# A change to a kernel

A Trainium2 kernel in raw Bass. Each change is traced through the code before it is run; then its result is given, and at the end why.

## The inputs

From the reference program:

~~~python
kernel_name = 'mk_gnn_preln_d4_gnn_r32_5a5eee'
~~~

The reference program's inputs, by name, type and shape:

~~~text
x: float32 [50000, 128]
src: int32 [50000]
dst: int32 [50000]
edge_weight: float32 [50000]
L0_gnn_W1: float32 [128, 128]
L0_gnn_b1: float32 [128]
L0_gnn_W2: float32 [128, 128]
L0_gnn_b2: float32 [128]
L1_gnn_W: float32 [128, 256]
L1_gnn_b: float32 [128]
L2_gnn_W_self1: float32 [128, 256]
L2_gnn_W_neigh1: float32 [128, 256]
L2_gnn_b1: float32 [256]
L2_gnn_W_self2: float32 [256, 128]
L2_gnn_W_neigh2: float32 [256, 128]
L2_gnn_b2: float32 [128]
L3_gnn_We1: float32 [257, 128]
L3_gnn_be1: float32 [128]
L3_gnn_We2: float32 [128, 128]
L3_gnn_be2: float32 [128]
L3_gnn_Wu1: float32 [256, 128]
L3_gnn_bu1: float32 [128]
L3_gnn_Wu2: float32 [128, 128]
L3_gnn_bu2: float32 [128]
L3_gnn_gamma: float32 [128]
L3_gnn_beta: float32 [128]
~~~

## The kernel

This version passes the check below. Parts that the changes do not touch are left out, as marked.

~~~python
from contextlib import ExitStack
import concourse.bass as bass
from concourse import mybir
F32 = mybir.dt.float32
F16 = mybir.dt.float16
I32 = mybir.dt.int32
ALU = mybir.AluOpType
ACT = mybir.ActivationFunctionType
ds = bass.ds
P = 128
NODES = 50000
EDGES = 50000
BLOCKS = 392
# ... lines 14 to 21 stand in the diff
WINS = STEPS // US
CH = 4
# ... lines 24 to 26 left out
Q4 = 4
BC = BLOCKS // Q4
GROUPS = BLOCKS // Q4
TURNS = GROUPS // 2
RING = 32
# ... lines 32 to 40 stand in the diff
    def turn(self, i, per, first=0):
        self.i, self.k, self.per, self.first = i, 0, per, first
# ... lines 43 to 61 left out
    def link(self, ins):
        self.after(self.mark(ins))
def staggered(eng, parts, chain=None, links=0):
    most = max(lag for lag, _ in parts)
    first = max(1, (most + 3) // 2)
    first += (TURNS - first) % 2
    for n in range(2 * first):
        for lag, do in parts:
            if n >= lag:
                do(*divmod(n - lag, 2))
    with eng.Fori(first, TURNS - 1, 2) as i:
        if chain:
            chain.turn(i, 2 * links, first)
        for b in range(4):
            for lag, do in parts:
                back, parity = divmod(b - lag, 2)
                do(i + back, parity)
        if chain:
            chain.over(TURNS)
    for n in range(GROUPS, GROUPS + most):
        for lag, do in parts:
            if n - lag < GROUPS:
                do(*divmod(n - lag, 2))
def program(nc, a, out):
    with ExitStack() as ctx, ExitStack() as early:
        def sb(name, shape, dt=F32):
            return ctx.enter_context(nc.sbuf_tensor(name, shape, dt))
        def tmp(name, shape, dt=F32):
            return early.enter_context(nc.sbuf_tensor(name, shape, dt))
        def sem(name):
            return ctx.enter_context(nc.semaphore(name))
        def pair(name):
            return [sem(f"{name}{k}") for k in range(2)]
        def dram(name, shape, dt=F32):
            return nc.dram_tensor(name, shape, dt).ap()
# ... lines 97 to 103 stand in the diff
        e_d = dram("messages", [(TILES + US) * P, P])
# ... lines 105 to 111 stand in the diff
            return t[:, :].rearrange("p (o d) -> p o d", o=1).broadcast_to([P, Q4, P])
        ident = sb("ident", [P, P])
        lane = sb("lane", [P, P])
        zero_h = sb("zero_h", [P, P], F16)
        srcT = sb("srcT", [P, TILES], I32); dstT = sb("dstT", [P, TILES], I32); ewT = sb("ewT", [P, TILES])
        dstrel = sb("dstrel", [P, STEPS])
# ... lines 118 to 124 stand in the diff
        w31 = sb("w31", [P, 2, 2 * P])
        ws1, wn1 = w31[:, 0, :], w31[:, 1, :]
# ... lines 127 to 134 left out
        XB = sb("XB", [P, 2, W4]); Z = sb("Z", [P, 2, W4]); HO = sb("HO", [P, 2, W4]); HT = sb("HT", [P, 2, W4])
        T12 = sb("T12", [P, 2, 2, W4]); T1 = T12[:, :, 0, :]; T2 = T12[:, :, 1, :]; src2T = sb("src2T", [P, TILES], I32)
        MV = sb("MV", [P, 2, Q4, 2]); ST = sb("ST", [P, 2, Q4, 6]); SC = sb("SC", [P, 2, Q4]); BI = sb("BI", [P, 2, Q4]); SD = sb("SD", [P, 2, Q4]); epsc = sb("epsc", [P, 1])
        src_o = tmp("src_o", [P, TILES], I32); dst_o = tmp("dst_o", [P, TILES], I32); ew_o = tmp("ew_o", [P, TILES])
        iota_i = tmp("iota_i", [P, STEPS], I32); iota_h = tmp("iota_h", [P, BLOCKS], F16)
# ... lines 140 to 146 stand in the diff
        sg_lo = tmp("sg_lo", [P, 4, P], F16)
        steps_c = tmp("steps_c", [P, BLOCKS]); steps_d2 = tmp("steps_d2", [P, BLOCKS]); dmat = tmp("dmat", [P, P])
        mvx = tmp("mvx", [P, BLOCKS, 2])
# ... lines 150 to 160 stand in the diff
        b_row = tmp("b_row", [P, STEPS]); t_bc = tmp("t_bc", [BC, STEPS]); t_cl = tmp("t_cl", [1, STEPS])
        ls_row = tmp("ls_row", [1, TILES]); ls_i = tmp("ls_i", [1, TILES], I32)
# ... lines 163 to 171 left out
        sel = tmp("sel", [BC, 2, STEPS])
        wl = tmp("wl", [P, 2 * P]); we2 = tmp("we2", [P, P]); we2T = tmp("we2T", [P, P]); be2col = tmp("be2col", [P, 1])
        ones = tmp("ones", [P, P]); zero = tmp("zero", [P, P])
        iota_f = tmp("iota_f", [P, STEPS]); nsrc = tmp("nsrc", [P, BLOCKS]); tab_q = tmp("tab_q", [1, WINS, STEPW], I32)
# ... lines 176 to 184 left out
        ps = [banks[:, k * W4:(k + 1) * W4] for k in range(8)]
# ... lines 186 to 191 left out
        s_cd = sem("count_diag"); s_cr = sem("count_rows"); s_pr = sem("precedence"); s_ro = sem("rank_sums")
# ... lines 193 to 196 left out
        s_rank = sem("rank_products"); s_rr = sem("rank_reads"); s_pack = pair("rows_packed")
        s_scat = pair("rows_placed"); s_el = sem("sorted_loaded"); s_ec = sem("sorted_cast")
        s_et = sem("sorted_turned"); s_er = sem("sorted_read"); s_sel = sem("tile_masks"); s_selm = sem("tile_products")
# ... lines 200 to 202 left out
        chunk_in = [sem(f"chunk_gathered{k}") for k in range(RING // GC)]
# ... lines 204 to 208 left out
        s_mma = sem("hidden_products"); s_hid = sem("hidden_made"); s_fin = sem("output_made")
# ... lines 210 to 221 stand in the diff
        def turns(d, w, i=0):
            return i * TURN[w][min(d, 6)] + TURNS * sum(TURN[w][:d])
# ... lines 224 to 226 left out
        def settled(eng, d):
            for what, sems in (("st", st), ("sv", sv), ("sh", sh)):
# ... lines 229 to 231 left out
        def entries(eng, table, n, most):
            return [nc.s_assert_within(v, 0, most, skip_runtime_bounds_check_because=why) for v in
                    nc.values_load_multi_w_load_instructions(table, engines=[eng.engine], min_val=0, max_val=most,
                                                             skip_runtime_bounds_check_because=why)[1]]
# ... lines 236 to 238 left out
        def Z4(i, b):
            k = i % 2
            return H[:, :, :, :].rearrange("p k b d -> p (k b d)")[:, ds(k * (2 * W4) + b * W4, W4)]
        def half_of(d, b, k):
# ... lines 243 to 250 stand in the diff
        @block.sync
        def _(sp):
# ... lines 253 to 279 left out
            for dst_, src_ in loads:
                sp.dma_start(dst_, src_, allow_slow_non_contiguous=True).then_inc(s_w, 16)
            sp.wait_ge(s_const, 3)
# ... lines 283 to 290 stand in the diff
                return do
            def load0(i, b, free):
# ... lines 293 to 324 stand in the diff
                sp.dma_start(e_in[:, k, :], edges.rearrange("(k t p) f -> k t (p f)", k=Q4, p=P)[k]).then_inc(s_el, 16)
# ... lines 326 to 328 left out
            sp.sem_inc(s_tq, 1)
            def placed(d, table, buf, ready, done):
                def do(i, b):
# ... lines 332 to 339 stand in the diff
                    g = 2 * i + b
                    sp.wait_ge(ready[0], g + (at(d, ready[1]) + 1))
                    stand(sp)
                    sp.dma_start(table[g], Z4(i, b) if buf is H else buf[:, b, :]).then_inc(done[b], 16)
                return do
            def loaded(d, table, buf, free, done):
                def do(i, b):
# ... lines 347 to 349 left out
                    sp.dma_start(buf[:, b, :] if len(buf.shape) == 3 else buf[:, b, 0, :], table[g]).then_inc(done[b], 16)
                return do
            def kept(d, what, sems):
# ... lines 353 to 369 stand in the diff
                           (2, whole_rows(3, states[3], H, (s_var, "var"), sv))])
            def placed5(i, b):
                g = 2 * i + b
                sp.wait_ge(s_t1, g + (at(5, "t1") + 1))
# ... lines 374 to 381 stand in the diff
                           (2, whole_rows(4, states[4], T2, (s_t2, "t2"), sv)), (2, placed(4, tabs[0], T1, (s_t1, "t1"), st))])
            kept(4, "sv", sv)
# ... lines 384 to 389 left out
            sp.wait_ge(win_done, 5 * WINS)
            sp.dma_start(tab_p[:, :, :], steps_d[:, :, :]).then_inc(s_steps, 16)
            def store_edges(i, b):
# ... lines 393 to 395 left out
                sp.dma_start(e_d.rearrange("(c t p) d -> c p t d", t=GC, p=P)[c], q(ES[:, b, :])).then_inc(est[b], 16)
            def load_edges(i, b):
                w = 2 * i + b
                for k in range(2):
                    if isinstance(w, int):
                        sp.wait_ge(est[k], 16 * min((w + 5 - k) // 2, TURNS))
# ... lines 402 to 407 left out
                sp.dma_start(M[:, (2 + b) * US:(3 + b) * US, :], e_d[ds(t0, US * P), :].rearrange("(t p) d -> p t d", p=P)).then_inc(etl[b], 16)
            def late6(i, b):
# ... lines 410 to 412 left out
                sp.dma_start(XB[:, b, :], states[5][g]).then_inc(late[b], 16)
            def load6(i, b):
# ... lines 415 to 418 left out
                sp.dma_start(RB[b], deg_row.rearrange("(g j) p -> g (j p)", j=Q4)[ds(g, 1), :]).then_inc(in_[b], 16)
            def store6(i, b):
# ... lines 421 to 433 stand in the diff
        @block.gpsimd
        def _(pool):
            nc.gpsimd.memset(src_o[:], PAD_NODE).then_inc(s_pad, 1)
            nc.gpsimd.memset(dst_o[:], PAD_NODE).then_inc(s_pad, 1)
            nc.gpsimd.memset(ew_o[:], 0.0).then_inc(s_pad, 1)
            nc.gpsimd.memset(epsc[:], EPS)
            nc.gpsimd.memset(ones[:], 1.0).then_inc(s_const, 1)
            nc.gpsimd.memset(zero[:], 0.0).then_inc(s_const, 1)
            nc.gpsimd.iota(iota_i[:], [[1, STEPS]], base=0, channel_multiplier=0).then_inc(s_const, 1)
# ... lines 443 to 462 left out
            def gather(table, idx, slot, done):
                nc.gpsimd.indirect_dma_start(out=M[:, slot, :], out_offset=None, in_=table,
                                             in_offset=bass.IndirectOffsetOnAxis(ap=idx, axis=0)).then_inc(done, 16)
# ... lines 466 to 537 left out
        def _(act):
            def copy(dst_, src_):
                return nc.scalar.activation(dst_, src_, ACT.Copy)
            def normed(d, src_):
# ... lines 542 to 548 stand in the diff
                    if d == 3:
                        need(act, st[b], turns(3, "st", i))
# ... lines 551 to 582 left out
            def turned_stored(d, table):
                def do(i, b):
# ... lines 585 to 587 left out
                    act.dma_start(table[g], HT[:, b, :]).then_inc(sh[b], 16)
                return do
            def product(d):
                def do(i, b):
                    g = 2 * i + b
                    act.wait_ge(s_mm, g + (at(d, "mm") + 1))
# ... lines 594 to 600 stand in the diff
            def sums(ph):
                def do(i, b):
                    w = 2 * i + b
                    spot = entries(act, tab_a[0:1, ds(w, 1), :].rearrange("o w k -> o (w k)"), 4, AGR * W4)
                    spot[0:2] = [nc.s_assert_within(x, 0, 3 * W4, skip_runtime_bounds_check_because=why) for x in spot[0:2]]
                    act.wait_ge(win_done, w + (WINS * ph + 1))
# ... lines 607 to 610 left out
                    copy(AG[:, ds(spot[2], W4)], banks[:, ds(spot[0], W4)]).then_inc(ev_first, 1)
                    copy(AG[:, ds(spot[3], W4)], banks[:, ds(spot[1], W4)]).then_inc(ev_act, 1)
                return do
            def signs(i, b):
                g = 2 * i + b
                for c in range(CH):
# ... lines 617 to 620 left out
                    nc.scalar.activation(sg_hi[:, c, :], iota_f[:, 0:BLOCKS], ACT.Sign, bias=shi[:, ds(col, 1)]).then_inc(s_sg, 1)
# ... lines 622 to 624 left out
            for t in (nsrc, nsr, ndr):
# ... lines 626 to 643 stand in the diff
            settled(act, 0)
            staggered(act, [(0, sums(0)), (2, turned(1)), (1, normed(1, Z)), (3, product(1))])
# ... lines 646 to 671 left out
            def copied6(i, b):
                g = 2 * i + b
                full_ = min(g + 2, WINS) if isinstance(g, int) else g + 2
                act.wait_ge(ev_act, full_ + WINS * 5)
                need(act, s_tr, g + (at(6, "tr") - 1))
                stand(act)
                copy(T1[:, b, :], held(i, b)).then_inc(s_pre, 1)
# ... lines 679 to 681 left out
        def _(pe):
            mm = nc.tensor.matmul
# ... lines 684 to 687 left out
            nc.tensor.transpose(ps[6][:, 2 * P:3 * P], we2[:, :], ident[:, :]).then_inc(s_wt, 1)
            pe.wait_ge(s_wt, 2)
            mm(ps[7][:, 0:P], we2T[:, :], wu1[:, 1, :], start=True, stop=True)
            mm(ps[7][0:1, P:2 * P], be2col[:, :], wu1[:, 1, :], start=True, stop=True).then_inc(s_wt, 1)
            for k in range(2):
                mm(ps[k][:, 0:BLOCKS], zero_h[:, 0:P], oh_bk[:, 0, :], start=True, stop=False, skip_group_check=True)
            def counted(i, b):
                g = 2 * i + b
                for c in range(CH):
# ... lines 697 to 699 left out
                    mm(ps[0][:, 0:BLOCKS], sg_lo[:, c, :], sg_hi[:, c, :], start=False, stop=False, skip_group_check=True).then_inc(s_hist, 1)
            staggered(pe, [(0, counted)])
            pe.wait_ge(s_const, 8)
# ... lines 703 to 730 stand in the diff
            for t in range(2):
# ... lines 732 to 740 left out
            def ranked(i, b):
                g = 2 * i + b
                for k in range(CH):
                    c = b * CH + k
                    bank = ps[4 + c % 2][:, 0:BLOCKS]
# ... lines 746 to 749 left out
                    mm(bank, upper_h[:, :], oh_bk[:, c, :], start=False, stop=False, skip_group_check=True).then_inc(s_rank, 1)
# ... lines 751 to 807 left out
            def walk(ph):
# ... lines 809 to 815 left out
                def do(i, b):
                    w = 2 * i + b
                    v = nc.values_load_multi_w_load_instructions(
                        tab_p[0:1, ds(w, 1), :].rearrange("o w k -> o (w k)"), engines=[pe.engine], min_val=0, max_val=1 << 28,
                        skip_runtime_bounds_check_because=why)[1]
# ... lines 821 to 865 left out
            def hidden6(i, b):
# ... lines 867 to 875 left out
                mm(ps[5], cm[:, :], RB[b], start=False, stop=True).then_inc(s_mma, 1)
# ... lines 877 to 884 left out
        def _(dve):
            v = nc.vector
            chain = Chain(dve, link_v)
# ... lines 888 to 893 left out
            v.tensor_copy(iota_f[:], iota_i[:]).then_inc(s_cv, 1)
            v.tensor_copy(iota_h[:], iota_i[:, 0:BLOCKS]).then_inc(s_cv, 1)
# ... lines 896 to 899 left out
            v.tensor_tensor(lower_h[:], ones_h[:], upper_h[:], ALU.subtract).then_inc(s_cv, 1)
# ... lines 901 to 910 stand in the diff
            dve.wait_ge(s_w, 16 * (NLOADS - 1))
            dve.sem_inc(s_cv, 1)
# ... lines 913 to 928 left out
            def hist(i, b):
                g = 2 * i + b
                for c in range(CH):
                    col = g * CH + c
                    need(dve, s_hist, col - 3)
                    v.tensor_scalar(oh_lo[:, c, :], iota_h[:, 0:P], dlo[:, ds(col, 1)], None, ALU.is_equal)
# ... lines 935 to 941 stand in the diff
            dve.wait_ge(s_hist, TILES)
            v.tensor_copy(steps_c[:, :], ps[0][:, 0:BLOCKS]).then_inc(s_deg, 1)
            v.tensor_copy(deg[:, :], ps[1][:, 0:BLOCKS]).then_inc(s_deg, 1)
# ... lines 945 to 952 stand in the diff
            v.tensor_tensor(dego[:, 1:BLOCKS], steps_d2[:, 1:BLOCKS], steps_d2[:, 0:BLOCKS - 1], ALU.subtract)
            link(v.tensor_tensor(dego[:, 0:1], steps_d2[:, 0:1], steps_d2[:, BLOCKS - 1:BLOCKS], ALU.add))
            link(v.tensor_scalar(dego[:, :], dego[:, :], 0.25, None, ALU.mult))
            dve.sem_inc(s_deg, 1)
# ... lines 957 to 985 stand in the diff
                v.tensor_scalar(nblk[:, k, :], ones[0:BC, :], blk[:, k:k + 1], float(-P), ALU.mult, ALU.mult)
                last = v.tensor_scalar(perm[:, k, :], iota_f[0:BC, 0:BLOCKS], rho[:, k:k + 1], None, ALU.is_equal)
# ... lines 988 to 990 left out
            link(v.tensor_copy(first[:, :], before_i[:, :]))
# ... lines 992 to 998 stand in the diff
            link(v.tensor_scalar(dclamp[:, :], degr[:, :], 1.0, None, ALU.max))
            v.reciprocal(rdr[:, :], dclamp[:, :])
            dve.wait_ge(s_dgt, 1)
            v.tensor_copy(dgT[:, :], ps[3][0:BC, :]).then_inc(s_dgc, 1)
            def rank_onehot(col, c):
                v.tensor_scalar(oh_bk[:, c % (2 * CH), :], iota_h[:, :], dhi[:, ds(col, 1)], None, ALU.is_equal).then_inc(s_rk, 1)
            dve.wait_ge(s_base, 1)
            rank_onehot(0, 0)
            dve.sem_inc(s_rr, 2)
# ... lines 1008 to 1014 left out
            dve.sem_inc(s_norm, 1)
            def rank(i, b):
                g = 2 * i + b
                for k in range(CH):
# ... lines 1019 to 1021 left out
                    v.tensor_tensor_reduce(junk[:, c % 2, :], ps[4 + c % 2][:, 0:BLOCKS], oh_bk[:, c, :], 1.0, 0.0,
                                           ALU.mult, ALU.add, posf[:, c:c + 1]).then_inc(s_rr, 1)
# ... lines 1024 to 1031 left out
            for kind in range(3):
                lo = 512 * kind if kind < 2 else 0
                for c in range(Q4):
# ... lines 1035 to 1038 left out
                    v.tensor_scalar(ge[:, 0:TABW[kind]], iota_f[0:BC, lo:lo + TABW[kind]], col, None, ALU.is_ge).then_inc(s_ge, 1)
                dve.wait_ge(s_tabm, n)
                got = ps[6 + kind % 2]
# ... lines 1042 to 1087 left out
            for n in range(3 * Q4):
                k, c = divmod(n, Q4)
                part = slice(c * BC, (c + 1) * BC)
# ... lines 1091 to 1095 left out
                    v.tensor_copy(e_dst[:, c, :], field)
                dve.wait_ge(s_et, n + 1)
# ... lines 1098 to 1111 stand in the diff
            dve.wait_ge(s_selm, 2 * Q4)
            link(v.tensor_copy(dstrel[:, 0:512], ps[2][:, 0:512]))
# ... lines 1114 to 1116 left out
            dve.sem_inc(s_rel, 1)
# ... lines 1118 to 1122 left out
            def onehots(ph):
                def do(i, b):
                    w = 2 * i + b
                    need(dve, win_done, w + (WINS * ph - 1))
                    lanes = (lanes_p if ph in (0, 1, 2, 4) else lane[:, :]).rearrange("p (o d) -> p o d", o=1).broadcast_to([P, US, P])
                    ids = dstrel[:, ds(w * US, US)].rearrange("p (s o) -> p s o", o=1).broadcast_to([P, US, P])
                    v.tensor_tensor(OH[:, b * US:(b + 1) * US, :], lanes, ids, ALU.is_equal).then_inc(oh_ready, 1)
                return do
            def summed(ph, g):
                full_ = min(g + 2, WINS) if isinstance(g, int) else g + 2
                dve.wait_ge(ev_act, full_ + WINS * ph)
# ... lines 1134 to 1140 left out
            def pre1(i, b):
                g = 2 * i + b
                summed(0, g)
                need(dve, s_ho, g + (at(1, "ho") - 1))
# ... lines 1145 to 1150 stand in the diff
                def roots(i, b):
                    g = 2 * i + b
# ... lines 1153 to 1155 left out
                def offsets(i, b):
                    chain.after(marks["roots"])
                    v.scalar_tensor_tensor(BI[:, b, :], MV[:, b, :, 0], -1.0, SC[:, b, :], ALU.mult, ALU.mult).then_inc(s_pre, 1)
                def biased(i, b):
                    dve.wait_ge(in_[b], turns(d, "in", i) + TURN["in"][d])
                    marks["biased"] = chain.mark(v.tensor_tensor(q(XB[:, b, :]), q(XB[:, b, :]), four(bias), ALU.add))
                def summed_rows(i, b):
                    g = 2 * i + b
                    summed(d - 1, g)
                    if bias is None:
                        dve.wait_ge(in_[b], turns(d, "in", i) + TURN["in"][d])
# ... lines 1167 to 1171 left out
                    scaled(i, b, col, lambda j: q(XB[:, b, :])[:, j, :], Z4(i, b)).then_inc(s_row, 1)
# ... lines 1173 to 1185 left out
            def added(d, other, done, what):
                def do(i, b):
# ... lines 1188 to 1194 stand in the diff
            settled(dve, 1)
# ... lines 1196 to 1202 left out
            def pre4(i, b):
# ... lines 1204 to 1207 left out
                v.tensor_tensor(q(HO[:, b, :]), q(held(i, b)), by_row, ALU.mult).then_inc(s_pre, 1)
# ... lines 1209 to 1215 stand in the diff
            staggered(dve, [(5, roots), (5, offsets), (4, summed_rows), (4, stats), (4, variances), (0, onehots(4)),
                            (6, added(5, lambda i, b: [four(be1bc)], st, "st"))], chain, 2)
            settled(dve, 5)
            def edges6(i, b):
                c = 2 * i + b
                dve.wait_ge(tiles_ready, c * GC + (TILES * 5 + GC))
# ... lines 1222 to 1226 left out
                v.tensor_tensor(q(ES[:, b, :]), q(ES[:, b, :]), M[:, (2 + b) * GC:(3 + b) * GC, :], ALU.add).then_inc(s_es, 1)
            def updated(i, b):
                g = 2 * i + b
                dve.wait_ge(s_mm, g + (at(6, "mm") + 1))
                link(v.tensor_tensor(q(Z[:, b, :]), q(ps[6 + b]), four(bu2bc), ALU.add))
                spread(6, b, Z[:, b, :]).then_inc(s_var, 1)
            def final(i, b):
# ... lines 1234 to 1236 left out
                dve.wait_ge(late[b], turns(6, "late", i) + 16)
# ... lines 1238 to 1267 left out
~~~

## The check

Each version is built for the chip and then run in the instruction-level simulator with its race detector on. The run must end, and the outputs must be finite and agree with the reference within bounds. A version can fail by a data race, a semaphore race, a deadlock, NaN or inf, wrong values, a read of memory that it has not written, or a refusal by the build. The simulator fills memory that was never written with NaN and refuses most reads of bytes that still belong to an earlier tile. The race detector takes semaphore waits and drains, with what follows from them, as order. Queue order serves between TensorE's matmuls and transposes, except in the row-tile case below; on another engine it does not order a compute instruction's write after an earlier compute instruction's read, whatever the distance. It also counts as data races, when nothing orders them, two engines on one PSUM bank and 32-partition quadrant, reads included; two matmuls from different row tiles of one tiling mode into one bank and quadrant; and two Pool instructions in which different Q7 cores both read or both write the same 16 partitions, the cores being counted from each operand's start partition. A wait on an engine's compute instruction covers its earlier compute instructions. Most reads of SBUF or PSUM bytes last written under another tensor's name are refused, padding included.

## Change 1, to the kernel above

~~~diff
--- before.py
+++ after.py
@@ -14,8 +14,6 @@
 TILES = 392
 NP = BLOCKS * P
 PAD_NODE = NP - 1
-FULL = NODES // P
-REST = NODES - FULL * P
 STEPS = TILES + BLOCKS
 US = 8
 STEPW = 2 * US
@@ -32,9 +30,11 @@
 GC = 4
 AGR = 52
 W4 = Q4 * P
+FULL = NODES // W4
+REST = (NODES - FULL * W4) // Q4
 EPS = 1e-5
 LEADE = 7
-assert STEPS % US == 0 and WINS == GROUPS and TILES == GC * GROUPS and FULL % Q4 == 2
+assert STEPS % US == 0 and WINS == GROUPS and TILES == GC * GROUPS and FULL == GROUPS - 1 and NODES % Q4 == 0
 class Chain:
     def __init__(self, eng, sem):
         self.eng, self.sem, self.done, self.i, self.k, self.per = eng, sem, 0, None, 0, 0
@@ -97,7 +97,6 @@
         edges = dram("edges_by_block", [NP, 4], I32)
         tabs = [dram("table_a", [NP, P]), dram("table_b", [NP, P])]
         pairs = dram("table_pairs", [2 * NP, P])
-        x_rank = dram("x_by_rank", [GROUPS, P, W4])
         states = {d: dram(f"state{d}", [GROUPS, P, W4]) for d in (2, 3, 4, 5)}
         h3_d = dram("h3_turned", [GROUPS, P, W4])
         h5_d = dram("h5_turned", [GROUPS, P, W4])
@@ -105,7 +104,9 @@
         deg_row = dram("deg_row", [BLOCKS, P])
         steps_d = dram("message_steps", [1, WINS, STEPW], I32)
         def rows(t, g):
-            return t.rearrange("(g j p) d -> g p j d", j=Q4, p=P)[g]
+            return t[0:(t.shape[0] // W4) * W4, :].rearrange("(g p j) d -> g p (j d)", j=Q4, p=P)[g]
+        def node_rows(t, r):
+            return t[ds(r, W4), :].rearrange("(p j) d -> p (j d)", j=Q4)
         def q(t):
             return t.rearrange("p (j d) -> p j d", j=Q4)
         def four(t):
@@ -118,7 +119,7 @@
         nsr = sb("nsr", [P, BLOCKS]); ndr = sb("ndr", [P, BLOCKS]); rdr = sb("rdr", [P, BLOCKS])
         tab_p = sb("tab_p", [1, WINS, STEPW], I32)
         tab_a = sb("tab_a", [1, WINS, 4], I32)
-        tab_w = sb("tab_w", [1, GROUPS + 6], I32); tab_s = sb("tab_s", [1, BLOCKS], I32); tab_t0 = sb("tab_t0", [1, WINS + 2], I32)
+        tab_w = sb("tab_w", [1, GROUPS + 6], I32); tab_s = sb("tab_s", [1, GROUPS], I32); tab_t0 = sb("tab_t0", [1, WINS + 2], I32)
         six = [sb(f"six{k}", [P, 8 * GC], I32) for k in range(2)]
         dix = [sb(f"dix{k}", [P, 8 * GC], I32) for k in range(2)]
         w1 = sb("w1", [P, P]); w2 = sb("w2", [P, P]); wlT = sb("wlT", [P, 2, P])
@@ -140,7 +141,7 @@
         upper = tmp("upper", [P, P]); upper_h = tmp("upper_h", [P, P], F16)
         lower_h = tmp("lower_h", [P, P], F16); ones_h = tmp("ones_h", [P, P], F16)
         part_i = tmp("part_i", [P, 1], I32); part_f = tmp("part_f", [P, 1])
-        cut_i = tmp("cut_i", [P, TILES], I32)
+        cut_i = tmp("cut_i", [P, TILES], I32); cut_j = tmp("cut_j", [P, TILES], I32)
         slo = tmp("slo", [P, TILES]); shi = tmp("shi", [P, TILES])
         dlo = tmp("dlo", [P, TILES]); dhi = tmp("dhi", [P, TILES + 1])
         oh_lo = tmp("oh_lo", [P, 4, P], F16); oh_hi = tmp("oh_hi", [P, 4, BLOCKS], F16)
@@ -150,11 +151,11 @@
         oh_bk = tmp("oh_bk", [P, 2 * CH, BLOCKS], F16)
         junk = tmp("junk", [P, 2, BLOCKS])
         deg = tmp("deg", [P, BLOCKS]); dego = tmp("dego", [P, BLOCKS]); degr = tmp("degr", [P, BLOCKS]); dclamp = tmp("dclamp", [P, BLOCKS])
-        cnt = tmp("cnt", [BC, Q4]); cntk = tmp("cntk", [BC, Q4]); big = tmp("big", [BC, 1])
-        pair_in = tmp("pair_in", [BC, Q4, 2]); rho = tmp("rho", [BC, Q4]); before = tmp("before", [BC, Q4])
+        cnt = tmp("cnt", [BC, Q4]); cntk = tmp("cntk", [BC, 1]); big = tmp("big", [BC, 1]); cum = tmp("cum", [BC, Q4]); tile_id = tmp("tile_id", [BC, Q4])
+        pair_in = tmp("pair_in", [BC, 2]); rho = tmp("rho", [BC, Q4]); before = tmp("before", [BC, Q4])
         before_i = tmp("before_i", [BC, Q4], I32); first = tmp("first", [BC, Q4]); start = tmp("start", [BC, Q4])
-        diag = tmp("diag", [BC, Q4, BC]); blk = tmp("blk", [BC, Q4])
-        tri = tmp("tri", [BC, BLOCKS]); prec = tmp("prec", [BC, Q4, BLOCKS]); perm = tmp("perm", [BC, Q4, BLOCKS])
+        diag = tmp("diag", [BC, BC, Q4]); diag1 = tmp("diag1", [BC, BC]); blk = tmp("blk", [BC, Q4])
+        tri = tmp("tri", [BC, BC]); prec = tmp("prec", [BC, BC]); perm = tmp("perm", [BC, Q4, BLOCKS])
         dT = tmp("dT", [BC, 2, W4]); blkrep = tmp("blkrep", [BC, Q4, P]); nblk = tmp("nblk", [BC, Q4, P])
         dgT = tmp("dgT", [BC, W4])
         ge = tmp("ge", [BC, 512])
@@ -210,12 +211,12 @@
         s_row = sem("rows_scaled")
         s_es = sem("edges_summed"); s_gl = sem("messages_made")
         in_ = pair("rows_loaded"); late = pair("late_loaded")
-        st = pair("table_stored"); sv = pair("state_stored"); sh = pair("turned_stored"); sx = pair("x_copied")
+        st = pair("table_stored"); sv = pair("state_stored"); sh = pair("turned_stored")
         est = pair("messages_stored"); etl = pair("messages_loaded")
         ONE = {"pre": [0] + [1] * 6, "var": [1, 0, 1, 1, 0, 1, 1], "sd": [0, 0, 1, 1, 0, 1, 1], "ho": [1, 1, 1, 1, 0, 1, 0], "tr": [1] * 7, "ht": [1] * 7,
                "mm": [1, 1, 1, 0, 1, 1, 1], "t1": [1, 1, 1, 0, 1, 1, 0], "t2": [0, 0, 1, 0, 1, 1, 0],
                "row": [0, 0, 1, 1, 0, 1, 0], "mma": [0, 0, 0, 0, 1, 0, 1], "hid": [0, 0, 0, 0, 1, 0, 1]}
-        TURN = {"in": [64, 0, 32, 16, 16, 16, 32], "late": [0, 0, 0, 0, 16, 0, 16], "st": [16, 64, 64, 64, 64, 64, 64],
+        TURN = {"in": [32, 0, 16, 16, 16, 16, 32], "late": [0, 0, 0, 0, 16, 0, 16], "st": [16] * 7,
                 "sv": [0, 0, 16, 16, 16, 16, 0], "sh": [0, 0, 0, 16, 0, 16, 0]}
         def at(d, w):
             return GROUPS * sum(ONE[w][:d])
@@ -243,8 +244,13 @@
             if d == 4:
                 return [ps[7 - 3 * h].rearrange("p (j k d) -> p j k d", j=2, k=2)[:, :, k, :] for h in range(2)]
             return [banks[:, 5 * W4:7 * W4].rearrange("p (j k d) -> p j k d", j=Q4, k=2)[:, :, k, :]]
-        def parts_of(d, t):
-            return [q(t)[:, 2 * h:2 * h + 2, :] for h in range(2)] if d == 4 else [q(t)]
+        def both(b):
+            return T12[:, b, :, :].rearrange("p k x -> p (k x)")
+        def parts_of(d, b, k):
+            if d == 5:
+                return [both(b).rearrange("p (j k d) -> p j k d", j=Q4, k=2)[:, :, k, :]]
+            t = q(T12[:, b, k, :])
+            return [t[:, 2 * h:2 * h + 2, :] for h in range(2)] if d == 4 else [t]
         block = ctx.enter_context(nc.Block())
         def stand(eng):
             eng.sem_inc(paced, 1)
@@ -283,8 +289,7 @@
             sp.dma_start(e_d[TILES * P:(TILES + US) * P].rearrange("(t p) d -> p t d", p=P),
                          zero[:, :].rearrange("p (t d) -> p t d", t=1).broadcast_to([P, US, P])).then_inc(s_ezero, 16)
             def rest(d):
-                return a["x"][FULL * P:NODES] if d < 6 else out[FULL * P:NODES]
-            x_rows = a["x"][0:(GROUPS - 1) * W4].rearrange("(g j p) d -> g p j d", j=Q4, p=P)
+                return (a["x"] if d < 6 else out)[FULL * W4:NODES].rearrange("(p j) d -> p (j d)", j=Q4)
             def rows_for(free):
                 def do(i, b):
                     load0(i, b, free)
@@ -293,32 +298,20 @@
                 g = 2 * i + b
                 need(sp, free, g - 1)
                 stand(sp)
-                if not isinstance(g, int) or g < GROUPS - 1:
-                    for h in range(2):
-                        sp.dma_start(q(XB[:, b, :])[:, 2 * h:2 * h + 2, :], x_rows[g][:, 2 * h:2 * h + 2, :]).then_inc(in_[b], 16)
+                if isinstance(g, int) and g == FULL:
+                    sp.dma_start(XB[0:REST, b, :], rest(0)).then_inc(in_[b], 16)
                     return
-                r0 = (GROUPS - 1) * W4
-                sp.dma_start(q(XB[:, b, :])[:, 0:2, :], a["x"][r0:r0 + 2 * P].rearrange("(j p) d -> p j d", p=P)).then_inc(in_[b], 16)
-                sp.dma_start(q(XB[:, b, :])[0:REST, 2, :], rest(0)).then_inc(in_[b], 16)
+                sp.dma_start(XB[:, b, :], rows(a["x"], g)).then_inc(in_[b], 16)
             def store0(i, b):
                 sp.wait_ge(s_t1, 2 * i + b + 1)
                 stand(sp)
-                sp.dma_start(rows(tabs[0], 2 * i + b), q(T1[:, b, :])).then_inc(st[b], 16)
-            def spots(g):
-                return entries(sp, tab_s[0:1, ds(g * Q4, Q4)], Q4, (BLOCKS - 1) * P)
+                sp.dma_start(rows(tabs[0], 2 * i + b), T1[:, b, :]).then_inc(st[b], 16)
+            def spot(g, most):
+                return entries(sp, tab_s[0:1, ds(g, 1)], 1, most * W4)[0]
             staggered(sp, [(1, rows_for(s_var))])
             sp.wait_ge(s_dgc, 1)
             sp.dma_start(deg_row.rearrange("(k c) p -> c k p", k=Q4), q(dgT[:, :])).then_inc(s_dr, 16)
-            def by_rank(i, b):
-                g = 2 * i + b
-                for j, r in enumerate(spots(g)):
-                    if isinstance(g, int) and g == GROUPS - 1 and j >= 2:
-                        part = slice((j - 2) * (REST // 2), (j - 1) * (REST // 2))
-                        sp.dma_start(q(x_rank[g])[part, 2, :], rest(2)[part]).then_inc(sx[b], 16)
-                        continue
-                    r = nc.s_assert_within(r, 0, (FULL - 1) * P, skip_runtime_bounds_check_because="the last two ranks are the last two blocks")
-                    sp.dma_start(q(x_rank[g])[:, j, :], a["x"][ds(r, P), :]).then_inc(sx[b], 16)
-            staggered(sp, [(1, store0), (1, by_rank)])
+            staggered(sp, [(1, store0)])
             for k in range(2):
                 sp.wait_ge(s_scat[k], 16 * TILES // 2)
             for k in range(Q4):
@@ -332,8 +325,7 @@
                     g = 2 * i + b
                     sp.wait_ge(ready[0], g + (at(d, ready[1]) + 1))
                     stand(sp)
-                    for j, r in enumerate(spots(g)):
-                        sp.dma_start(table[ds(r, P), :], q(buf[:, b, :])[:, j, :]).then_inc(done[b], 16)
+                    sp.dma_start(node_rows(table, spot(g, FULL)), buf[:, b, :]).then_inc(done[b], 16)
                 return do
             def whole_rows(d, table, buf, ready, done):
                 def do(i, b):
@@ -353,17 +345,14 @@
                 for k in range(2):
                     sp.wait_ge(sems[k], turns(d + 1, what))
             staggered(sp, [(0, placed(1, tabs[1], T1, (s_t1, "t1"), st))])
-            for k in range(2):
-                sp.wait_ge(sx[k], 64 * TURNS)
             def load2(i, b):
                 g = 2 * i + b
                 need(sp, s_row, g + (at(2, "row") - 1))
                 stand(sp)
-                sp.dma_start(XB[:, b, 0:2 * P], x_rank[g][:, 0:2 * P]).then_inc(in_[b], 16)
-                if isinstance(g, int) and g == GROUPS - 1:
-                    sp.dma_start(q(XB[:, b, :])[0:REST, 2, :], rest(2)).then_inc(in_[b], 16)
+                if isinstance(g, int) and g == FULL:
+                    sp.dma_start(XB[0:REST, b, :], rest(2)).then_inc(in_[b], 16)
                     return
-                sp.dma_start(XB[:, b, 2 * P:4 * P], x_rank[g][:, 2 * P:4 * P]).then_inc(in_[b], 16)
+                sp.dma_start(XB[:, b, :], node_rows(a["x"], spot(g, FULL - 1))).then_inc(in_[b], 16)
             staggered(sp, [(1, load2), (5, placed(2, tabs[0], T1, (s_t1, "t1"), st)), (5, whole_rows(2, states[2], T2, (s_t2, "t2"), sv))])
             kept(2, "sv", sv)
             staggered(sp, [(3, placed(3, tabs[1], HO, (s_ho, "ho"), st)), (0, loaded(3, states[2], XB, (s_row, "row"), in_)),
@@ -374,8 +363,7 @@
                 stand(sp)
                 sp.wait_ge(s_t2, g + (at(5, "t2") + 1))
                 stand(sp)
-                for j, r in enumerate(spots(g)):
-                    sp.dma_start(pairs.rearrange("(n k) d -> n k d", k=2)[ds(r, P), :, :], T12[:, b, :, j * P:(j + 1) * P]).then_inc(st[b], 16)
+                sp.dma_start(node_rows(pairs.rearrange("(n k) d -> n (k d)", k=2), spot(g, FULL)), both(b)).then_inc(st[b], 16)
             kept(3, "sv", sv)
             kept(3, "sh", sh)
             staggered(sp, [(0, loaded(4, h3_d, Z, (s_mma, "mma"), in_)), (0, loaded(4, states[3], XB, (s_t2, "t2"), late)),
@@ -421,13 +409,10 @@
                 g = 2 * i + b
                 sp.wait_ge(s_fin, g + 1)
                 stand(sp)
-                for j, r in enumerate(spots(g)):
-                    if isinstance(g, int) and g == GROUPS - 1 and j >= 2:
-                        part = slice((j - 2) * (REST // 2), (j - 1) * (REST // 2))
-                        sp.dma_start(rest(6)[part], q(T2[:, b, :])[part, 2, :]).then_inc(st[b], 16)
-                        continue
-                    r = nc.s_assert_within(r, 0, (FULL - 1) * P, skip_runtime_bounds_check_because="the last two ranks are the last two blocks")
-                    sp.dma_start(out[ds(r, P), :], q(T2[:, b, :])[:, j, :]).then_inc(st[b], 16)
+                if isinstance(g, int) and g == FULL:
+                    sp.dma_start(rest(6), T2[0:REST, b, :]).then_inc(st[b], 16)
+                    return
+                sp.dma_start(node_rows(out, spot(g, FULL - 1)), T2[:, b, :]).then_inc(st[b], 16)
             staggered(sp, [(LEADE + 3, load6), (0, store_edges), (5, load_edges), (LEADE + 5, late6), (LEADE + 7, store6)])
             for k in range(2):
                 sp.wait_ge(st[k], turns(7, "st"))
@@ -542,7 +527,7 @@
                 def do(i, b):
                     g = 2 * i + b
                     if d == 0:
-                        act.wait_ge(in_[b], i * 32 + (TURNS * 32 + 32))
+                        act.wait_ge(in_[b], i * 16 + (TURNS * 16 + 16))
                     else:
                         act.wait_ge(s_pre, g + (at(d, "pre") + 1))
                     need(act, s_tr, g + (at(d, "tr") - 1))
@@ -594,7 +579,7 @@
                     need(act, st[b], turns(d, "st", i))
                     stand(act)
                     from_ = [q(ps[6 + b] if d == 0 else ps[5 + b])] if d < 2 else half_of(d, b, 0)
-                    for part, bank in zip(parts_of(d, T1[:, b, :]), from_):
+                    for part, bank in zip(parts_of(d, b, 0), from_):
                         last = copy(part, bank)
                     last.then_inc(s_t1, 1)
                 return do
@@ -626,18 +611,14 @@
                 nc.scalar.activation(t[:, :], t[:, :], ACT.Sqrt)
             nc.scalar.activation(sdx[:, :], mvx[:, :, 1], ACT.Sqrt, bias=epsc[:, 0:1]).then_inc(s_pow, 1)
             act.wait_ge(s_norm, 1)
-            x_rows = a["x"][0:(GROUPS - 1) * W4].rearrange("(g j p) d -> g p j d", j=Q4, p=P)
             def rows0(i, b):
                 g = 2 * i + b
                 need(act, s_ho, g - 1)
                 stand(act)
-                if not isinstance(g, int) or g < GROUPS - 1:
-                    for h in range(2):
-                        act.dma_start(q(XB[:, b, :])[:, 2 * h:2 * h + 2, :], x_rows[g][:, 2 * h:2 * h + 2, :]).then_inc(in_[b], 16)
+                if isinstance(g, int) and g == FULL:
+                    act.dma_start(XB[0:REST, b, :], a["x"][FULL * W4:NODES].rearrange("(p j) d -> p (j d)", j=Q4)).then_inc(in_[b], 16)
                     return
-                r0 = (GROUPS - 1) * W4
-                act.dma_start(q(XB[:, b, :])[:, 0:2, :], a["x"][r0:r0 + 2 * P].rearrange("(j p) d -> p j d", p=P)).then_inc(in_[b], 16)
-                act.dma_start(q(XB[:, b, :])[0:REST, 2, :], a["x"][FULL * P:NODES]).then_inc(in_[b], 16)
+                act.dma_start(XB[:, b, :], rows(a["x"], g)).then_inc(in_[b], 16)
             staggered(act, [(5, product(0)), (4, turned(0)), (3, normed(0, XB)), (1, rows0)])
             act.wait_ge(s_rel, 1)
             act.wait_ge(s_tq, 17)
@@ -703,28 +684,24 @@
             pe.wait_ge(s_deg, 1)
             mm(ps[5][:, 0:BLOCKS], dmat[:, :], steps_c[:, :], start=True, stop=True).then_inc(s_df, 1)
             pe.wait_ge(s_deg, 2)
+            by_place = lambda t, k: t[:, :].rearrange("p (t k) -> p k t", k=Q4)[:, k, :]
             for k in range(Q4):
-                last = mm(ps[2][0:BC, k:k + 1], deg[:, k * BC:(k + 1) * BC], ones[:, 0:1], start=True, stop=True)
+                mm(ps[2][0:BC, k:k + 1], by_place(deg, k), ones[:, 0:1], start=True, stop=True)
+            for k in range(Q4):
+                last = mm(ps[2][0:BC, Q4:Q4 + 1], by_place(deg, k), ones[:, 0:1], start=(k == 0), stop=(k == Q4 - 1))
             last.then_inc(s_cnt, 1)
             pe.wait_ge(s_deg, 3)
             for t, (k, src_) in enumerate(((6, deg), (7, dego))):
                 for c in range(Q4):
-                    last = nc.tensor.transpose(ps[k][0:BC, c * P:(c + 1) * P], src_[:, c * BC:(c + 1) * BC], ident[:, :])
+                    last = nc.tensor.transpose(ps[k][0:BC, c * P:(c + 1) * P], by_place(src_, c), ident[:, :])
             last.then_inc(s_dt, 1)
             pe.wait_ge(s_cd, 1)
-            for c in range(Q4):
-                last = mm(ps[3][0:BC, c * BC:(c + 1) * BC], ones[0:BC, 0:BC], diag[:, c, :], start=(c == 0), stop=False, skip_group_check=True)
-            last.then_inc(s_cr, 1)
+            mm(ps[3][0:BC, 0:BC], ones[0:BC, 0:BC], diag1[:, :], start=True, stop=True).then_inc(s_cr, 1)
             pe.wait_ge(s_pr, 1)
-            for n in range(Q4):
-                for k in range(Q4):
-                    last = mm(ps[2][0:BC, 8 + 2 * n:10 + 2 * n], prec[:, k, n * BC:(n + 1) * BC], pair_in[:, k, :], start=(k == 0), stop=(k == Q4 - 1))
-            last.then_inc(s_ro, 1)
+            mm(ps[2][0:BC, 8:10], prec[:, :], pair_in[:, :], start=True, stop=True).then_inc(s_ro, 1)
             pe.wait_ge(s_diag, 1)
             for k in range(2):
-                for c in range(Q4):
-                    last = mm(ps[4 + k][:, c * BC:(c + 1) * BC], ones[0:BC, :], diag[:, c, :],
-                              start=(c == 0), stop=False, skip_group_check=True)
+                last = mm(ps[4 + k][:, 0:BLOCKS], ones[0:BC, :], diag[:, :, :].rearrange("c t k -> c (t k)"), start=True, stop=False, skip_group_check=True)
             last.then_inc(s_base, 1)
             pe.wait_ge(s_pm, 1)
             pe.wait_ge(s_dd, 1)
@@ -901,10 +878,14 @@
             dve.wait_ge(s_cv, 3)
             dve.wait_ge(s_load, 96)
             for t, lo, hi in ((src_o, slo, shi), (dst_o, dlo, dhi)):
-                link(v.tensor_scalar(cut_i[:], t[:], P - 1, None, ALU.bitwise_and))
-                link(v.tensor_copy(lo[:], cut_i[:]))
-                link(v.tensor_scalar(cut_i[:], t[:], 7, None, ALU.logical_shift_right))
-                link(v.tensor_copy(hi[:, 0:TILES], cut_i[:]))
+                v.tensor_scalar(cut_j[:], t[:], Q4 - 1, None, ALU.bitwise_and)
+                link(v.tensor_scalar(cut_i[:], t[:], 9, 2, ALU.logical_shift_right, ALU.logical_shift_left))
+                link(v.tensor_tensor(cut_i[:], cut_i[:], cut_j[:], ALU.bitwise_or))
+                v.tensor_copy(hi[:, 0:TILES], cut_i[:])
+                link(v.tensor_scalar(cut_j[:], t[:], 2, P - 1, ALU.logical_shift_right, ALU.bitwise_and))
+                link(v.tensor_copy(lo[:], cut_j[:]))
+            link(v.tensor_scalar(cut_i[:], cut_i[:], 7, None, ALU.logical_shift_left))
+            link(v.tensor_tensor(dst_o[:], cut_i[:], cut_j[:], ALU.bitwise_or))
             v.tensor_scalar(slo[:], slo[:], -1.0, 0.5, ALU.mult, ALU.add)
             link(v.tensor_scalar(shi[:], shi[:], -1.0, 0.5, ALU.mult, ALU.add))
             dve.sem_inc(s_sb, 1)
@@ -935,7 +916,7 @@
                     v.tensor_scalar(oh_hi[:, c, :], iota_h[:, :], dhi[:, ds(col, 1)], None, ALU.is_equal).then_inc(s_oh, 1)
             def pre0(i, b):
                 g = 2 * i + b
-                dve.wait_ge(in_[b], i * 32 + 32)
+                dve.wait_ge(in_[b], i * 16 + 16)
                 link(spread(0, b, XB[:, b, :]))
                 v.tensor_copy(mvx[:, ds(g * Q4, Q4), :], MV[:, b, :, :]).then_inc(s_var, 1)
             staggered(dve, [(0, hist), (1, pre0)], chain, 2)
@@ -945,8 +926,9 @@
             v.memset(sg_hi, 0.0)
             dve.wait_ge(s_deg, 2)
             for k in range(Q4):
-                v.tensor_scalar(blk[:, k:k + 1], part_f[0:BC, :], float(k * BC), None, ALU.add)
-            link(v.tensor_scalar(big[:, :], part_f[0:BC, :], float((Q4 - 1) * BC + 1 - FULL), 0.0, ALU.add, ALU.max))
+                v.tensor_scalar(tile_id[:, k:k + 1], part_f[0:BC, :], float(k * BC), None, ALU.add)
+                v.tensor_scalar(blk[:, k:k + 1], part_f[0:BC, :], float(Q4), float(k), ALU.mult, ALU.add)
+            link(v.tensor_scalar(big[:, :], part_f[0:BC, :], float(1 - FULL), 0.0, ALU.add, ALU.max))
             link(v.tensor_scalar(big[:, :], big[:, :], float(1 << 20), None, ALU.mult))
             dve.wait_ge(s_df, 1)
             link(v.tensor_copy(steps_d2[:, :], ps[5][:, 0:BLOCKS]))
@@ -957,29 +939,28 @@
             v.tensor_scalar(nsrc[:, :], dego[:, :], 1.0, None, ALU.max)
             dve.wait_ge(s_cnt, 1)
             link(v.tensor_copy(cnt[:, :], ps[2][0:BC, 0:Q4]))
-            v.tensor_copy(cntk[:, 0:Q4 - 1], cnt[:, 0:Q4 - 1])
-            v.tensor_tensor(cntk[:, Q4 - 1:Q4], cnt[:, Q4 - 1:Q4], big[:, :], ALU.add)
-            v.memset(pair_in[:, :, 0], 1.0)
-            link(v.tensor_copy(pair_in[:, :, 1], cnt[:, :]))
-            for k in range(Q4):
-                last = v.tensor_scalar(diag[:, k, :], ident[0:BC, 0:BC], cntk[:, k:k + 1], None, ALU.mult)
-            last.then_inc(s_cd, 1)
+            v.memset(pair_in[:, 0:1], 1.0)
+            v.tensor_copy(pair_in[:, 1:2], ps[2][0:BC, Q4:Q4 + 1])
+            link(v.tensor_tensor(cntk[:, :], ps[2][0:BC, Q4:Q4 + 1], big[:, :], ALU.add))
+            v.tensor_scalar(diag1[:, :], ident[0:BC, 0:BC], cntk[:, :], None, ALU.mult).then_inc(s_cd, 1)
+            v.memset(cum[:, 0:1], 0.0)
+            link(v.tensor_copy(cum[:, 1:2], cnt[:, 0:1]))
+            for k in range(2, Q4):
+                link(v.tensor_tensor(cum[:, k:k + 1], cum[:, k - 1:k], cnt[:, k - 1:k], ALU.add))
             dve.wait_ge(s_dt, 1)
             v.tensor_copy(dT[:, 0, :], ps[6][0:BC, :])
             v.tensor_copy(dT[:, 1, :], ps[7][0:BC, :]).then_inc(s_dd, 1)
             dve.wait_ge(s_cr, 1)
-            crow = ps[3][0:BC, 0:BLOCKS]
+            crow = ps[3][0:BC, 0:BC]
+            link(v.tensor_scalar(tri[:, :], iota_f[0:BC, 0:BC], part_f[0:BC, :], None, ALU.is_gt))
+            link(v.scalar_tensor_tensor(tri[:, :], crow, cntk[:, :], tri[:, :], ALU.is_equal, ALU.mult))
+            v.scalar_tensor_tensor(prec[:, :], crow, cntk[:, :], tri[:, :], ALU.is_gt, ALU.add).then_inc(s_pr, 1)
+            dve.wait_ge(s_ro, 1)
             for k in range(Q4):
-                link(v.tensor_scalar(tri[:, :], iota_f[0:BC, 0:BLOCKS], blk[:, k:k + 1], None, ALU.is_gt))
-                link(v.scalar_tensor_tensor(tri[:, :], crow, cntk[:, k:k + 1], tri[:, :], ALU.is_equal, ALU.mult))
-                link(v.scalar_tensor_tensor(prec[:, k, :], crow, cntk[:, k:k + 1], tri[:, :], ALU.is_gt, ALU.add))
-            dve.sem_inc(s_pr, 1)
-            dve.wait_ge(s_ro, 1)
-            sums_ = ps[2][0:BC, 8:16].rearrange("p (n k) -> p n k", k=2)
-            v.tensor_copy(rho[:, :], sums_[:, :, 0])
-            link(v.tensor_copy(before[:, :], sums_[:, :, 1]))
+                v.tensor_scalar(rho[:, k:k + 1], ps[2][0:BC, 8:9], float(Q4), float(k), ALU.mult, ALU.add)
+            link(v.tensor_scalar(before[:, :], cum[:, :], ps[2][0:BC, 9:10], None, ALU.add))
             for k in range(Q4):
-                last = v.tensor_scalar(diag[:, k, :], ident[0:BC, 0:BC], before[:, k:k + 1], None, ALU.mult)
+                last = v.tensor_scalar(diag[:, :, k], ident[0:BC, 0:BC], before[:, k:k + 1], None, ALU.mult)
             last.then_inc(s_diag, 1)
             for k in range(Q4):
                 v.tensor_scalar(blkrep[:, k, :], ones[0:BC, :], blk[:, k:k + 1], float(P), ALU.mult, ALU.mult)
@@ -992,7 +973,7 @@
             link(v.tensor_tensor(start[:, :], first[:, :], rho[:, :], ALU.add))
             dve.wait_ge(s_dp, 1)
             v.tensor_scalar(nsr[:, :], ps[1][:, 0:BLOCKS], 1.0, None, ALU.max)
-            v.tensor_copy(tab_s[:, :], ps[2][0:1, 0:BLOCKS])
+            v.tensor_copy(tab_s[:, :], ps[2][0:1, 0:BLOCKS].rearrange("o (g k) -> o g k", k=Q4)[:, :, 0])
             v.tensor_copy(degr[:, :], ps[0][:, 0:BLOCKS]).then_inc(s_dg, 1)
             dve.wait_ge(s_dg, 1)
             v.tensor_scalar(ndr[:, :], degr[:, :], 1.0, None, ALU.max).then_inc(s_clamp, 1)
@@ -1098,14 +1079,11 @@
                 got = ps[n % 2][:, 0:BC]
                 if k == 0:
                     v.tensor_scalar(src2T[:, part], got, 2.0, None, ALU.mult)
-                if k == 1:
-                    v.tensor_scalar(dstT[:, part], got, 2.0, 1.0, ALU.mult, ALU.add).then_inc(s_er, 1)
-                else:
-                    v.tensor_copy((srcT, dstT, ewT)[k][:, part], got).then_inc(s_er, 1)
+                v.tensor_copy((srcT, dstT, ewT)[k][:, part], got).then_inc(s_er, 1)
             for c in range(Q4):
                 if c:
                     dve.wait_ge(s_selm, 2 * c - 1)
-                v.tensor_scalar(sel[:, 0, :], t_bc[:, :], blk[:, c:c + 1], None, ALU.is_equal).then_inc(s_sel, 1)
+                v.tensor_scalar(sel[:, 0, :], t_bc[:, :], tile_id[:, c:c + 1], None, ALU.is_equal).then_inc(s_sel, 1)
                 if c:
                     dve.wait_ge(s_selm, 2 * c)
                 v.tensor_scalar(sel[:, 1, :], b_row[0:BC, :], rho[:, c:c + 1], None, ALU.is_equal).then_inc(s_sel, 1)
@@ -1145,6 +1123,13 @@
                 scaled(i, b, ndr, lambda j: b1_p, Z[:, b, :]).then_inc(s_pre, 1)
             settled(dve, 0)
             constants()
+            node, part = (XB[:, k, 0:TILES].bitcast(I32) for k in range(2))
+            v.tensor_scalar(node, dstT[:, :], P - 1, 2, ALU.bitwise_and, ALU.logical_shift_left)
+            link(v.tensor_scalar(part, dstT[:, :], 7, Q4 - 1, ALU.logical_shift_right, ALU.bitwise_and))
+            link(v.tensor_tensor(node, node, part, ALU.bitwise_or))
+            link(v.tensor_scalar(part, dstT[:, :], 9, 9, ALU.logical_shift_right, ALU.logical_shift_left))
+            link(v.tensor_tensor(node, node, part, ALU.bitwise_or))
+            v.tensor_scalar(dstT[:, :], node, 2.0, 1.0, ALU.mult, ALU.add)
             staggered(dve, [(0, onehots(0)), (2, pre1)])
             def walked(d, col, bias):
                 marks = {}
@@ -1188,7 +1173,7 @@
                     g = 2 * i + b
                     dve.wait_ge(s_t1, g + (at(d, "t1") + 1))
                     need(dve, done[b], turns(d, what, i))
-                    for part, bank, more in zip(parts_of(d, T2[:, b, :]), half_of(d, b, 1), other(i, b)):
+                    for part, bank, more in zip(parts_of(d, b, 1), half_of(d, b, 1), other(i, b)):
                         last = v.tensor_tensor(part, bank, more, ALU.add)
                     last.then_inc(s_t2, 1)
                 return do
@@ -1209,7 +1194,7 @@
             def based4(i, b):
                 dve.wait_ge(late[b], turns(4, "late", i) + 16)
                 link(v.tensor_tensor(q(XB[:, b, :]), q(XB[:, b, :]), four(sb2bc), ALU.add))
-            staggered(dve, [(0, onehots(3)), (5, added(4, lambda i, b: parts_of(4, XB[:, b, :]), sv, "sv")), (1, pre4), (3, based4)], chain, 1)
+            staggered(dve, [(0, onehots(3)), (5, added(4, lambda i, b: [q(XB[:, b, :])[:, 2 * h:2 * h + 2, :] for h in range(2)], sv, "sv")), (1, pre4), (3, based4)], chain, 1)
             settled(dve, 4)
             constants()
             roots, offsets, biased, summed_rows, stats, variances = walked(5, rdr, None)
~~~

### Trace

**Step 1. The hunks in order.**
1. FULL counts groups of 512 rows, REST the partitions of the last group; the assert follows.
2. `x_rank` is gone.
3. `rows` maps node = 512g+4p+j; `node_rows` is new.
4. `tab_s` holds GROUPS entries.
5. `cut_j` added; `cum`, `tile_id`, `diag1` added; `cntk`, `pair_in`, `tri`, `prec` shrink; `diag` reordered.
6. `sx` removed; TURN "in" and "st" change.
7. `both`, `parts_of`: phase 5 interleaves k inside T12.
8. SP load0, store0, placed, load2, placed5, store6: one DMA each.
9. ACT waits, product's destinations, rows0.
10. PE: counts, transposes, ranking on ps[2], ps[3], bases on ps[4], ps[5].
11. DVE: id split, dst_o rewrite, ranking, `tab_s`, dstT scratch in XB, `added`.

**Step 2. Constants and edges.** FULL = 50000//512 = 97, REST = (50000-49664)/4 = 84, GROUPS = 98, so the assert holds. For lag 1, `staggered` gives most=1, first=2, then 3 by parity. The loop runs i=3..47, so the largest symbolic g is 2*47+3-1 = 96. g=97 comes from the tail as an int. load0, rows0 and load2 all have lag 1 and store6 has lag 14, so `isinstance(g, int) and g == FULL` always catches the last group. `rows(a["x"], g)` cuts x to 49664 rows, exactly 97 groups; tabs give 98. Does XB hold unwritten bytes in partitions 84..127 at g=97? Slot 1 was filled fully by g=95, so stale finite data is read there.

**Step 3. Semaphore counts.** in_[b], phase 0: 49 DMAs from SP and 49 from ACT, 32 per turn. pre0 waits i*16+16; normed(0) waits 49*16+i*16+16. Phase 2 starts at 49*32 and adds 16, as `load2` posts. Every st phase now posts one DMA per group, 16 per turn; the last wait is 7*16*49. Could two DMAs on in_[b] mix? load0(g) needs s_var ≥ g-1, so g-2 has been consumed. The only waits on sx went with its increments.

**Step 4. New numbering.** Block = (t>>9)<<2 | (t&3), lane = (t>>2)&127. PAD_NODE 50175 gives 97*4+3 = 391 and lane 127, in range. XB holds node 512g+4p+j at partition p, column block j, so block 4g+j and lane p agree with mvx and nsrc. The DVE order: cut_j is written first without a link, but the linked cut_i behind it covers it; the OR is linked; the copy to hi is covered by the next link before cut_i is rewritten. After the loop cut_i and cut_j hold the dst parts, and dst_o = block<<7 | lane. Bit operations on int32 are exact. Readers of dst_o stand in left-out lines; those packing by rank would follow DVE work issued later than this.

**Step 5. Counts and rank.** `by_place(deg, k)` is [128, 98] with step 4, a legal free step. Four single-matmul groups write ps[2] columns 0..3, then a four-matmul group writes column 4. Each start clears bits, not data, and the finished columns need no further accumulation, as the Trainium skill's PSUM page states. DVE waits s_cnt, reads ps[2], then sends s_pr before PE writes columns 8:10, so no bank is shared at once. big is max(part-96, 0)<<20, nonzero only for group 97. prec[c,m] is 1 when c sorts before m, so rho is ascending and group 97 gets rank 97. rho[:,k] = 4*rank+k and before = group base + cum[k]; cum is 0, c0, c0+c1, c0+c1+c2, linked at each step.

**Step 6. Operand legality.** `tensor_scalar(before, cum, ps[2][0:BC, 9:10])` takes a pointer scalar from PSUM. The Trainium skill's VectorE page speaks of pointer scalars in PSUM, and the PSUM page does not count them as tensor inputs. cntk reads one PSUM tensor and one SBUF tensor. diag[:, :, k] is a strided SBUF write; flattened it is [98, 392] with column 4t+k, matching ps[4+k][:, 0:392], under one bank. All columns get their bits set there, so `ranked` adds onto the bases.

**Step 7. Does coarser sorting break the window schedule?** `summed` requires group g finished after g+2 windows, 8(g+2) steps. An ascending prefix of g+1 groups holds at most about 512(g+1) edges, so it ends near step 4(g+1)+4(g+1) = 8g+8, below 8g+16. Forcing group 97 last costs little, for it carries 336 nodes and 176 pads. Within a group one block may be heavy: tile ≤ r+4, so at step 8w+7 tile ≤ 4w+5, still chunk w+1. load_edges at w=0 waits for chunks 0..3; t0 ≤ 4w+2 plus eight tiles reaches 4w+9, chunk w+2. It holds. The PE waits in `walk` are left out.

**Step 8. Masks and placing.** tile_id = 98c+part matches t_bc; blk and rho share index c, so nblk and the rank mask still select one block. tab_s takes every fourth entry: 128*4*group = 512*group. placed allows 97*512, and 49664+512 = 50176 = NP. x and out allow 96*512, ending at 49664. The last group is written by rest(6) from 84 partitions. SP's `s_dgc` wait comes after DVE's tab_s copy.

**Step 9. dstT and the XB scratch.** Is XB free? `settled(dve, 0)` waits for all phase-0 table stores; those follow s_t1 from ACT, issued after every normed(0) read of XB. node = lane<<2 | j | g<<9 inverts step 4; node and part are linked before reuse, and 2*node+1 stays below 2^24. load2(0) has no effective s_row wait, yet SP first passes all of placed(1), whose s_t1 follows pre1's s_pre, issued behind the scratch. The stale integers in XB are overwritten before phase 2 reads them. Phase-5 pool use of dstT comes behind ring and window waits, which follow DVE's onehots; those lines are left out.

**Step 10. Interleaved T12.** In phase 5 ACT writes [j, k=0, d] across the old T2 half. Can it meet the phase-4 store of T2? DVE starts its phase-5 work, which feeds normed, turned and mm, only after `settled(dve, 4)`, covering sv. Within the phase ACT waits st of g-2, and placed5 waits both s_t1 and s_t2. Pairs rows take (k d) per node, and both(b) is (j k d), so the store gives 2n and 2n+1 correctly. Phase 6: DVE waits `settled(dve, 5)`; ACT's T1 write had to follow the same store already, and that store follows DVE's write too.

**Step 11. Space.** cut_j adds 1568 bytes; prec alone gives back 5880. The total shrinks.

**Step 12. Weighing.** No fault was followed to the end. The riskiest new access is the XB scratch against load2, closed by SP's passage through placed(1) waiting on s_t1. Left-out readers of dst_o and dstT, and the PSUM pointer scalar, carry the remaining risk. The forecast is a pass.

Verdict before the run: it passes the check (chance of passing: 82 in 100).

### Result

The version passed the check. It also gave the right result on a Trainium2 chip.

## Why change 1 passed

A near version deadlocked:

~~~text
DeadlockException: Deadlock detected!
simulate(): machine quiescent with 13 timeline(s) still parked — deadlock:
  Core 0: DVE waits for ACT, ACT waits for PE, PE waits for DVE.
  The program has branches, so an instruction said to be still to come may never run.
  Core 0: DVE is stuck at I-25024 (BNStats, kernel.py:904): rows_loaded0 (Sem181) is 16 and must be >= 32. ACT I-7853 (DMACopy, kernel.py:621) would add 16, but comes 76 instructions after I-7681, where ACT is stuck; 54 more instructions would add to it.
[cut]
~~~

From that version to this one:

~~~diff
--- before.py
+++ after.py
@@ -917,5 +917,5 @@
             def pre0(i, b):
                 g = 2 * i + b
-                dve.wait_ge(in_[b], i * 32 + 32)
+                dve.wait_ge(in_[b], i * 16 + 16)
                 link(spread(0, b, XB[:, b, :]))
                 v.tensor_copy(mvx[:, ds(g * Q4, Q4), :], MV[:, b, :, :]).then_inc(s_var, 1)
~~~

The easiest break lies in the loads of phase 0. Previously `load0` posted two DMAs on `in_[b]` per group, and `pre0` waited `i * 32 + 32`. Now each group gets one DMA, so `in_[b]` rises by 16, and `dve.wait_ge(in_[b], i * 16 + 16)` asks for exactly that. Its partners moved too: TURN "in" is 32 for phase 0 (49 SP and 49 ACT loads of 16 per parity), and `normed(0)` waits `i * 16 + (TURNS * 16 + 16)`.

The near version kept the old wait. Its message reads `rows_loaded0 (Sem181) is 16 and must be >= 32`: group 0 had posted its only increment. The next SP load into that slot, group 2, needs `s_var` to reach 1, which only the stuck `pre0` supplies. The other source named is an ACT DMACopy (likely `rows0`), 76 instructions behind the point where ACT is stuck. ACT waits for PE and PE for DVE, likely through the sign, one-hot and histogram loop. The rule comes from the code: a wait must not ask for more than the increments that can arrive before the waiting engine moves on. The message confirms it.

The trace in hindsight. Step 3 decided it: it recounted one DMA per group against both phase-0 waits and the phase-2 base of 49*32. Steps 4 and 9 leaned on left-out readers of `dst_o` and `dstT`, step 7 on left-out lines of `walk`, and steps 9 and 10 on the partly printed `settled`. The pass settles these for the simulator's check, and the correct chip result supports them there. It also settles that the PSUM pointer scalar in `before` was accepted by the build and gave right values.

To carry over. When a change alters how many DMAs fill a buffer per turn, recount every wait on that semaphore, including those of later phases and of other engines, against the increments that can arrive before the waiting engine moves on.
